# A change to a kernel

A Trainium2 kernel in raw Bass. Each change is traced through the code before it is run; then its result is given, and at the end why.

## The inputs

From the reference program:

~~~python
kernel_name = 'mk_metaformer_d1_conv_nchw1024_568e23'
~~~

The reference program's inputs, by name, type and shape:

~~~text
x: float32 [16, 1024, 12, 16]
L0_conv_cheb: float32 [3, 1024, 1024]
L0_conv_W1: float32 [12]
L0_conv_W2: float32 [16, 12]
L0_conv_W3: float32 [16]
L0_conv_bs: float32 [1, 1024, 1024]
L0_conv_Vs: float32 [1024, 1024]
L0_conv_U1: float32 [1024]
L0_conv_U2: float32 [16, 1024]
L0_conv_U3: float32 [16]
L0_conv_be: float32 [1, 12, 12]
L0_conv_Ve: float32 [12, 12]
L0_conv_Theta: float32 [3, 16, 16]
L0_ffn_W_base: float32 [1024, 1024]
L0_ffn_b_base: float32 [1024]
L0_ffn_gate_W: float32 [10, 1024]
L0_ffn_gate_b: float32 [10]
L0_ffn_lora_down: float32 [10, 4, 1024]
L0_ffn_lora_up: float32 [10, 1024, 4]
~~~

## The kernel

This version passes the check below. Parts that the changes do not touch are left out, as marked.

~~~python
import concourse.bass as bass
from concourse import mybir
from contextlib import ExitStack
B, N, T, F, K = 16, 1024, 12, 16, 3
P = 128
NT = N // P
C = T * F
HC = C // 2
HT = T // 2
KC = K * C
EXP, RANK = 10, 4
GC = EXP + EXP * RANK
# ... lines 13 to 16 left out
X_UP, K_UP = 256.0, 256.0
Y_UP = 32.0
V_UP, SIG_UP = 4096.0, 16384.0
CH_UP = 8192.0
W_UP, Z_UP = 4096.0, 256.0
def metaformer_program(nc, a, out):
    f32, f16, i32, u32 = mybir.dt.float32, mybir.dt.float16, mybir.dt.int32, mybir.dt.uint32
    ALU, ACT, AX = mybir.AluOpType, mybir.ActivationFunctionType, mybir.AxisListType
    ABSMAX = bass.bass_isa.ReduceOp.absmax
    def wait(eng, sem, value):
        if not (isinstance(value, int) and value <= 0):
            eng.wait_ge(sem, value)
    y_d = nc.dram_tensor("y_scratch", (B, P, NT, 2, KC), f16).ap()
    lr_d = nc.dram_tensor("lr_scratch", (B, 48, 2, N), f16).ap()
    x2_d = nc.dram_tensor("x2_scratch", (B, N, C), f32).ap()
# ... lines 32 to 35 left out
    with root:
        def make(stack):
            def sb(name, shape, dt=f32):
                return stack.enter_context(nc.sbuf_tensor(name, shape, dt))
            def ps(name, shape, dt=f32):
                return stack.enter_context(nc.psum_tensor(name, shape, dt))
# ... lines 42 to 53 stand in the diff
            for _ in range(3):
                link(nc.vector.scalar_tensor_tensor(half, guess, -0.5, guess, ALU.mult, ALU.mult))
                link(nc.vector.tensor_tensor(half, half, v, ALU.mult))
                link(nc.vector.scalar_tensor_tensor(guess, half, 1.5, guess, ALU.add, ALU.mult))
        NEWTON = 12
# ... lines 59 to 61 left out
        p2 = rsb("p2", [P, 8])
        rp2 = rsb("rp2", [P, 8])
        fac = rsb("fac", [P, 8])
        s_rootc = rsem("s_rootc")
        THETA, W1, W2, W3, VS, CHEB, WB, GD = range(8)
        mid = ExitStack()
        with mid:
            msb, mps, msem = make(mid)
            cheb = msb("cheb", [P, K, NT, N])
            vt = msb("vt_split", [P, 2, NT, N], f16)
            with ExitStack() as st:
                sb, ps, sem = make(st)
                amax = sb("amax", [P, 8])
                am_all = sb("am_all", [P, 8])
                vmax = sb("vmax", [P, NT])
# ... lines 77 to 85 left out
                thr = sb("thr", [HC, K, F])
                w2r = sb("w2r", [HC, 48])
                w3r = sb("w3r", [HC, 1])
                iw = sb("iw", [T, 16])
# ... lines 90 to 93 left out
                xr = sb("xr", [HC, 2, N])
                junk = sb("junk", [HC, N], f16)
                sm = sb("sm", [HC, 2, 2])
                sm2 = sb("sm2", [HC, 2])
                nmean = sb("nmean", [HC, 2])
# ... lines 99 to 103 left out
                rs = sb("rs", [HC, 2])
                nmr = sb("nmr", [HC, 2])
# ... lines 106 to 109 left out
                xt = sb("xt", [HC, 2, 2, 2, N], f16)
# ... lines 111 to 118 left out
                etr = sb("etr", [T, 2, HT, F])
                er = sb("er", [HC, 2, 16])
                kf = sb("kf", [HC, 2, K, T, F])
                kx = sb("kx", [HC, 2, 2, 2, KC], f16)
                klf = sb("klf", [HC, 2, P])
                kl = sb("kl", [HC, 2, 2, 2, P], f16)
                mh = sb("mh", [112, 512], f16)
                lrt = sb("lrt", [112, N], f16)
                yt = sb("yt", [P, 2, 2, KC], f16)
                p_y = ps("p_y", [P, 2, 2, 512])
                p_t = ps("p_t", [P, 2, 512])
                p_s = ps("p_s", [P, 512])
                p_e = ps("p_e", [P, 512])
# ... lines 132 to 143 left out
                with nc.Block() as block:
                    @block.sync
                    def _(sp):
                        sp.dma_start(xf[:, 0], x_b[0]).then_inc(s_x[0], 16)
                        sp.dma_start(ua[:, :, :], a["ua"].rearrange("(t p) c -> p t c", p=P)).then_inc(s["c"], 16)
                        for dst, src in ((ident, "ident"), (lrm, "lrm"), (sel_t, "sel_t"), (sel_u3, "sel_u3"), (sel_f, "sel_f"),
                                         (thr, "thr"), (w2r, "w2r"), (w3r, "w3r"), (iw, "iw"), (be, "be"), (vet, "vet")):
                            d = dst[:, :, :] if len(dst.shape) == 3 else dst[:, :]
                            sp.dma_start(d, a[src]).then_inc(s["c"], 16)
                        sp.dma_start(xf[:, 1], x_b[1]).then_inc(s_x[1], 16)
                        def step(i, par, p, load):
                            if load:
# ... lines 156 to 167 stand in the diff
                            step(2 * d + 1, 1, 2 * d, True)
                        step(B - 2, 0, B - 3, True)
                        step(B - 1, 1, B - 2, False)
                        step(None, 0, B - 1, False)
                        sp.wait_ge(s["lrst"], 32 * B)
                        for h in range(2):
                            sp.wait_ge(s_yst[h], 16 * B * NT // 2)
                    @block.gpsimd
                    def _(pool):
                        nc.gpsimd.memset(ones[:, :], 1.0 / N).then_inc(s_rootc, 1)
                        nc.gpsimd.memset(amax[:, :], 0.0).then_inc(s_rootc, 1)
# ... lines 179 to 199 stand in the diff
                            x_low(2 * d + 1, 1)
                            pool.wait_ge(s["wmax"], d)
                            pool.dma_start(wstage[:, :], a["wt"].rearrange("(t p) o -> t p o", p=P)[d + 1]).then_inc(s["w"], 16)
                        x_low(B - 2, 0)
# ... lines 204 to 207 left out
                        nc.gpsimd.partition_all_reduce(am_all[:, CHEB:8], amax[:, CHEB:8], P, ABSMAX).then_inc(s["allC"], 1)
                    @block.vector
                    def _(dve):
                        def linker(sem_):
                            count = [0]
                            def link(ins):
                                count[0] += 1
                                ins.then_inc(sem_, 1)
                                dve.wait_ge(sem_, count[0])
                            return link
                        def powers(link, lo, hi):
                            link(nc.vector.tensor_scalar(am_all[:, lo:hi], am_all[:, lo:hi], 1e-30, None, ALU.max))
                            link(nc.vector.tensor_scalar(p2[:, lo:hi].bitcast(u32), am_all[:, lo:hi].bitcast(u32), 0x7F800000,
                                                         None, ALU.bitwise_and))
                            link(nc.vector.reciprocal(rp2[:, lo:hi], p2[:, lo:hi]))
                        dve.wait_ge(s["c"], 16 * 12)
                        dve.wait_ge(s_rootc, 5)
                        nc.vector.tensor_reduce(amax[0:HC, THETA:THETA + 1], thr[:, :, :], AX.XY, ALU.max,
                                                apply_absolute_value=True).then_inc(s["aA"], 1)
                        nc.vector.tensor_copy(amax[0:T, W1:W1 + 1], iw[:, 12:13]).then_inc(s["aA"], 1)
                        nc.vector.tensor_reduce(amax[0:HC, W2:W2 + 1], w2r[:, :], AX.X, ALU.max,
                                                apply_absolute_value=True).then_inc(s["aA"], 1)
                        nc.vector.tensor_copy(amax[0:HC, W3:W3 + 1], w3r[:, :]).then_inc(s["aA"], 1)
                        dve.wait_ge(s["uas"], 1)
                        nc.vector.tensor_scalar(uas[:, :], p_s[0:HC, 0:18], float(N), None, ALU.mult).then_inc(s["uasc"], 1)
                        dve.wait_ge(s["allA"], 1)
                        link = linker(s["pA"])
# ... lines 235 to 242 left out
                        def lr_low(p, h):
                            if p is None:
                                return
                            dve.wait_ge(s["lrh"], 2 * p + h + 1)
                            wait(dve, s["lrst"], 32 * p)
                            nc.vector.scalar_tensor_tensor(lrt[:, 512 * h:512 * h + 512], p_t[0:112, h, :], 1.0 / (X_UP * K_UP),
                                                           mh[:, :], ALU.mult, ALU.subtract).then_inc(s["lrl"], 1)
                        def y_low(p, t):
                            if p is None:
                                return
                            dve.wait_ge(s["yh"], 8 * p + t + 1)
                            nc.vector.scalar_tensor_tensor(
                                yt[:, t % 2, 1, :].rearrange("p (h c) -> p h c", h=2), p_y[:, t % 2, :, 0:KC // 2],
                                Y_UP / (X_UP * K_UP), yt[:, t % 2, 0, :].rearrange("p (h c) -> p h c", h=2),
                                ALU.mult, ALU.subtract).then_inc(s["yl"], 1)
                        def tables(part, d):
                            if part == 1:
                                dve.wait_ge(s["cheb"], 16 * K)
                                nc.vector.tensor_reduce(chmax[:, bass.ts(d, 1)], cheb[:, :, :, :].rearrange("p k t j -> p (k t j)")
                                                        [:, bass.ts(d, K * NT * N // 8)], AX.X, ALU.max,
                                                        apply_absolute_value=True).then_inc(s["chmax"], 1)
                            else:
# ... lines 265 to 296 stand in the diff
                                                    ALU.mult).then_inc(s["qs"], 1)
# ... lines 298 to 374 stand in the diff
                        dve.wait_ge(s["chmax"], 8)
                        nc.vector.tensor_reduce(amax[:, CHEB:CHEB + 1], chmax[:, :], AX.X, ALU.max).then_inc(s["aC"], 1)
                        dve.wait_ge(s["wmax"], 8)
                        nc.vector.tensor_reduce(amax[:, WB:WB + 1], wmax[:, :], AX.X, ALU.max).then_inc(s["aC"], 1)
                        dve.wait_ge(s["allC"], 1)
                        link = linker(s["pC"])
                        powers(link, CHEB, 8)
                        link(nc.vector.tensor_scalar(fac[:, 2:3], rp2[:, CHEB:CHEB + 1], CH_UP, None, ALU.mult))
                        link(nc.vector.scalar_tensor_tensor(fac[:, 3:4], p2[:, CHEB:CHEB + 1], 1.0 / (CH_UP * Y_UP),
                                                            p2[:, THETA:THETA + 1], ALU.mult, ALU.mult))
                    @block.scalar
                    def _(act):
                        def lr_high(p, h):
                            if p is None:
                                return
                            act.wait_ge(s["lr"], 2 * p + h + 1)
                            wait(act, s["lrl"], 2 * p + h)
                            nc.scalar.activation(mh[:, :], p_t[0:112, h, :], ACT.Copy, scale=lrm[0:112, 0:1]).then_inc(s["lrh"], 1)
                        def y_high(p, t):
                            if p is None:
                                return
                            act.wait_ge(s["y"], 8 * p + t + 1)
                            wait(act, s_yst[t % 2], 64 * p + 16 * (t // 2))
# ... lines 398 to 451 stand in the diff
                    def _(pe):
                        def lr(p, pp, h):
                            n = 0
                            for half in range(2):
                                for w, m in ((0, 0), (0, 1), (1, 0)):
                                    last = nc.tensor.matmul(p_t[:, h, :], kl[:, pp, w, half, :], xt[:, pp, m, half, 512 * h:512 * h + 512],
                                                            start=(n == 0), stop=(n == 5))
                                    n += 1
                            last.then_inc(s["lr"], 1)
                        def y(p, pp, t):
                            if p is None:
                                return
                            wait(pe, s["yl"], 8 * p + t - 1)
                            n = 0
                            for half in range(2):
                                for w, m in ((0, 0), (0, 1), (1, 0)):
                                    for c in range(2):
                                        last = nc.tensor.matmul(p_y[:, t % 2, c, 0:KC // 2], xt[:, pp, w, half, t * P:(t + 1) * P],
                                                                kx[:, pp, m, half, c * (KC // 2):(c + 1) * (KC // 2)],
                                                                start=(n == 0), stop=(n == 5))
                                    n += 1
                            last.then_inc(s["y"], 1)
                        def transposes(i, par, r):
                            if r >= 2:
                                pe.wait_ge(s["cp"], 4 * i + r - 1)
                            h, q = r // 2, r % 2
                            for t in range(4):
# ... lines 479 to 484 stand in the diff
                                if isinstance(i, int):
                                    pe.wait_ge(s_x[par], 16 * (i // 2) + 16)
                                else:
                                    pe.wait_ge(s_x[par], 16 * d + 16)
                                if p is not None:
# ... lines 490 to 495 stand in the diff
                                        last = nc.tensor.matmul(p_s[0:HC, 64 * h:64 * h + 18], xf[:, par, t, h * HC:(h + 1) * HC], ua[:, t, :],
                                                                start=(t == 0), stop=(t == NT - 1))
                                last.then_inc(s["q"], 1)
                                transposes(i, par, 2)
                                transposes(i, par, 3)
                            if p is not None:
                                pe.wait_ge(s["kll"], p + 1)
                                pe.wait_ge(s["xtl"], p + 1)
                                if i is not None:
                                    pe.wait_ge(s["cp"], 4 * i + 3)
                                lr(p, pp, 0)
                                if i is not None:
# ... lines 508 to 515 stand in the diff
                                for h in range(2):
                                    nc.tensor.matmul(p_e[0:F, 0:T], qs[:, h, 0:F], sel_u3[:, h, :], start=(h == 0), stop=(h == 1))
# ... lines 518 to 540 stand in the diff
                        for t in range(NT):
                            last = nc.tensor.matmul(p_s[0:HC, 0:18], ones[:, 0:HC], ua[:, t, :], start=(t == 0), stop=(t == NT - 1))
                        last.then_inc(s["uas"], 1)
# ... lines 544 to 546 left out
            with ExitStack() as st:
                sb, ps, sem = make(st)
                bst = sb("bs_tile", [P, 2, NT, P])
                lr = sb("lr", [P, 2, N], f16)
                z = sb("z", [P, NT, P])
                sig = sb("sig", [P, 2, 2, NT, P], f16)
                et2 = sb("e_t", [P, N])
# ... lines 554 to 602 left out
                with nc.Block() as block:
                    @block.sync
                    def _(sp):
                        def load_lr(b):
                            sp.dma_start(lr[0:48, :, :], lr_d[b]).then_inc(s_lr, 16)
                        def load_bs(j):
                            sp.dma_start(bst[:, j % 2], a["bs"][j % NT]).then_inc(s_bs[j % 2], 16)
                        def store(b, j):
                            wait(sp, s_x2, 8 * b + j + 1)
                            sp.dma_start(x2_b[b, :, j], x2t[:, j % 2]).then_inc(s_st[j % 2], 16)
                        def begin():
                            sp.wait_ge(s_lrpad, 1)
# ... lines 615 to 617 left out
                        def slot(b, j, first, last):
# ... lines 619 to 621 left out
                            if more:
                                wait(sp, s_z, 16 * b + 2 * j + 2)
# ... lines 624 to 821 left out
        with ExitStack() as st:
# ... lines 823 to 879 left out
            with nc.Block() as block:
# ... lines 881 to 939 left out
                        def link(ins):
                            links[0] += 1
                            ins.then_inc(s["f"], 1)
                            dve.wait_ge(s["f"], links[0])
# ... lines 944 to 1028 left out
                def _(act):
                    def prepare():
                        act.wait_ge(s["f"], 1)
                        act.wait_ge(s["c"], 16 * 5)
                        nc.scalar.activation(gx[:, 0], gst[:, :, :], ACT.Copy, scale=fc[:, 1:2]).then_inc(s["gh"], 1)
                    def w_high(lo, hi):
                        for t in range(lo, hi):
                            act.wait_ge(s_w[t // 4], 16)
                            nc.scalar.activation(wx[:, 0, t], wst[:, t], ACT.Copy, scale=fc[:, 0:1]).then_inc(s["wh"], 1)
                    def step(g, par, pg):
                        peeled = isinstance(g, int) and g == 0
                        def evac(t):
                            wait(act, s["o"], 8 * pg + t + 1)
                            wait(act, s_out[t % 4], 32 * pg + 16 * (t // 4))
                            nc.scalar.activation(ob[:, t % 4, :], p_o[:, t % 4, 0:TOK], ACT.Copy, scale=fc[:, 2:3]).then_inc(s["oev"], 1)
                        def z_high(h):
# ... lines 1045 to 1048 left out
                            nc.scalar.activation(zx[:, par, 0, 4 * h:4 * h + 4], zc[:, 4 * h:4 * h + 4], ACT.Copy, scale=Z_UP).then_inc(s["zh"], 1)
# ... lines 1050 to 1055 left out
                        if g is not None:
                            act.wait_ge(s["xc"], g + 1)
                            wait(act, s["sqs"], g)
                            nc.scalar.activation(sq3[:, :, :], zc[:, :, :], ACT.Square).then_inc(s["sq"], 1)
# ... lines 1060 to 1075 left out
                def _(pe):
                    def step(g, par, pg):
                        def gate():
                            pe.wait_ge(s["zl"], 2 * pg + 2)
                            for q in range(TG):
                                for c in range(NT):
                                    for w, m in ((0, 0), (0, 1), (1, 0)):
                                        last = nc.tensor.matmul(p_g[0:HC, q, 0:GC], zx[:, 1 - par, w, c, q * HC:(q + 1) * HC], gx[:, m, c],
                                                                start=(c == 0 and w == 0 and m == 0), stop=(c == NT - 1 and w == 1))
                            last.then_inc(s["gate"], 1)
                        def base(t):
                            wait(pe, s["oev"], 8 * pg + t - 3)
                            for c in range(NT):
                                for w, m in ((0, 0), (0, 1), (1, 0)):
                                    nc.tensor.matmul(p_o[:, t % 4, 0:TOK], wx[:, w, c, t * P:(t + 1) * P], zx[:, 1 - par, m, c],
                                                     start=(c == 0 and w == 0 and m == 0), stop=False)
                        def lora(t):
                            nc.tensor.matmul(p_o[:, t % 4, 0:TOK], upt[:, t * P:(t + 1) * P], hwt[:, :], start=False,
                                             stop=True).then_inc(s["o"], 1)
                        if pg is not None:
                            if isinstance(pg, int) and pg == 0:
                                pe.wait_ge(s["gl"], 1)
                            gate()
                            if isinstance(pg, int) and pg == 0:
                                pe.wait_ge(s["upl"], 1)
                                pe.wait_ge(s["wl"], NT)
                            base(0)
                        if g is not None:
                            pe.wait_ge(s["sum"], g + 1)
                            nc.tensor.matmul(p_m[:, 0:TOK], ones[:, :], sums3[:, :], start=True, stop=True).then_inc(s["mean"], 1)
                        if pg is not None:
                            base(1)
                            pe.wait_ge(s["hw"], pg + 1)
                            wait(pe, s["hwt"], pg)
                            for q in range(TG):
                                last = nc.tensor.transpose(p_h[:, q * HC:(q + 1) * HC], hw[:, q, :], ident[0:HC, 0:HC])
                            last.then_inc(s["hwtr"], 1)
                            base(2)
# ... lines 1114 to 1125 stand in the diff
                    pairs(pe, step, lambda: None)
def kernel(**inputs):
    import numpy as np
    import concourse.bacc as _bacc
# ... lines 1130 to 1134 left out
    sel_u3 = np.zeros((T, F, T), f4)
    for t in range(T):
        sel_u3[t, :, t] = g["U3"]
    lay = {
        "x": g["x"],
        "cheb": g["cheb"].reshape(K, NT, P, N).transpose(2, 0, 1, 3),
        "bs": g["bs"][0].reshape(NT, P, NT, P).transpose(2, 1, 0, 3),
        "vst": g["Vs"].T,
        "ua": np.concatenate([g["U2"].T, g["U1"][:, None], np.zeros((N, 1), f4)], 1),
# ... lines 1144 to 1146 left out
        "thr": np.tile(g["Theta"].transpose(1, 0, 2), (HT, 1, 1)),
        "w2r": np.tile(W2t, (HT, 4)),
        "w3r": np.tile(g["W3"][:, None], (HT, 1)),
# ... lines 1150 to 1172 left out
~~~

## The check

Each version is built for the chip and then run in the instruction-level simulator with its race detector on. The run must end, and the outputs must be finite and agree with the reference within bounds. A version can fail by a data race, a semaphore race, a deadlock, NaN or inf, wrong values, a read of memory that it has not written, or a refusal by the build. The simulator fills memory that was never written with NaN and refuses most reads of bytes that still belong to an earlier tile. The race detector takes semaphore waits and drains, with what follows from them, as order. Queue order serves between TensorE's matmuls and transposes, except in the row-tile case below; on another engine it does not order a compute instruction's write after an earlier compute instruction's read, whatever the distance. It also counts as data races, when nothing orders them, two engines on one PSUM bank and 32-partition quadrant, reads included; two matmuls from different row tiles of one tiling mode into one bank and quadrant; and two Pool instructions in which different Q7 cores both read or both write the same 16 partitions, the cores being counted from each operand's start partition. A wait on an engine's compute instruction covers its earlier compute instructions. Most reads of SBUF or PSUM bytes last written under another tensor's name are refused, padding included.

## Change 1, to the kernel above

~~~diff
--- before.py
+++ after.py
@@ -42,12 +42,15 @@
             def sem(name):
                 return stack.enter_context(nc.semaphore(name))
             return sb, ps, sem
-        def newton_rsqrt(dve, var, scale, v, bits, guess, half, chain, base, eps):
-            k = [base]
+        def newton_rsqrt(dve, var, scale, v, bits, guess, half, chain, base, eps, between=()):
+            k, n = [base], [0]
             def link(ins):
-                k[0] = k[0] + 1
+                k[0], n[0] = k[0] + 1, n[0] + 1
                 ins.then_inc(chain, 1)
                 dve.wait_ge(chain, k[0])
+                for after, work in between:
+                    if after == n[0]:
+                        work()
             link(nc.vector.tensor_scalar(v, var, scale, eps, ALU.mult, ALU.add))
             link(nc.vector.tensor_scalar(bits.bitcast(u32), v.bitcast(u32), 1, None, ALU.logical_shift_right))
             link(nc.vector.tensor_scalar(guess.bitcast(i32), bits.bitcast(i32), -1.0, 1597463007.0, ALU.mult, ALU.add))
@@ -156,12 +159,13 @@
                                 sp.wait_ge(s["tr"], 4 * i)
                                 sp.dma_start(xf[:, 1 - par], x_b[i + 1]).then_inc(s_x[1 - par], 16)
                             if p is not None:
-                                sp.wait_ge(s["lrl"], 2 * p + 2)
-                                for g in range(2):
-                                    sp.dma_start(lr_d[p, :, g], lrt[64 * g:64 * g + 48, :]).then_inc(s["lrst"], 16)
                                 for t in range(NT):
                                     sp.wait_ge(s["yl"], 8 * p + t + 1)
                                     sp.dma_start(y_d[p, :, t], yt[:, t % 2, :, :]).then_inc(s_yst[t % 2], 16)
+                                    if t == 4:
+                                        sp.wait_ge(s["lrl"], 2 * p + 2)
+                                        for g in range(2):
+                                            sp.dma_start(lr_d[p, :, g], lrt[64 * g:64 * g + 48, :]).then_inc(s["lrst"], 16)
                         step(1, 1, 0, True)
                         with sp.Fori(1, B // 2 - 1) as d:
                             step(2 * d, 0, 2 * d - 1, True)
@@ -179,21 +183,21 @@
                         nc.gpsimd.memset(klf[:, :, :], 0.0).then_inc(s_rootc, 1)
                         nc.gpsimd.memset(rg[:, :], 0.0).then_inc(s_rootc, 1)
                         nc.gpsimd.memset(sgt[:, :], 0.0).then_inc(s_rootc, 1)
-                        pool.dma_start(cheb[:, 1], a["vst"].rearrange("(t p) n -> p t n", p=P)).then_inc(s["vs"], 16)
                         pool.wait_ge(s["aA"], 4)
                         nc.gpsimd.partition_all_reduce(am_all[:, 0:4], amax[:, 0:4], P, ABSMAX).then_inc(s["allA"], 1)
+                        pool.dma_start(cheb[:, 1], a["vst"].rearrange("(t p) n -> p t n", p=P)).then_inc(s["vs"], 16)
                         for k in (0, 2):
                             pool.dma_start(cheb[:, k], a["cheb"][:, k]).then_inc(s["cheb"], 16)
                         pool.dma_start(gstage[:, :, :], a["gt"].rearrange("(t p) e -> p t e", p=P)).then_inc(s["gd"], 16)
-                        pool.wait_ge(s["aB"], 1)
-                        nc.gpsimd.partition_all_reduce(am_all[:, VS:VS + 1], amax[:, VS:VS + 1], P, ABSMAX).then_inc(s["allB"], 1)
                         pool.dma_start(wstage[:, :], a["wt"][P:2 * P, :]).then_inc(s["w"], 16)
                         def x_low(i, par):
                             pool.wait_ge(s["xth"], i + 1)
                             nc.gpsimd.tensor_tensor(xt[:, par, 1], xr[:, :, :], xt[:, par, 0], ALU.subtract).then_inc(s["xtl"], 1)
                         x_low(0, 0)
+                        pool.wait_ge(s["aB"], 1)
+                        nc.gpsimd.partition_all_reduce(am_all[:, VS:VS + 1], amax[:, VS:VS + 1], P, ABSMAX).then_inc(s["allB"], 1)
                         x_low(1, 1)
-                        pool.wait_ge(s["vl"], 1)
+                        pool.wait_ge(s["vl"], NT)
                         pool.dma_start(cheb[:, 1], a["cheb"][:, 1]).then_inc(s["cheb"], 16)
                         with pool.Fori(1, B // 2 - 1) as d:
                             x_low(2 * d, 0)
@@ -265,32 +269,79 @@
                                 dve.wait_ge(s["w"], 16 * NT if isinstance(d, int) else 16 * d)
                                 nc.vector.tensor_reduce(wmax[:, bass.ts(d, 1)], wstage[:, :], AX.X, ALU.max,
                                                         apply_absolute_value=True).then_inc(s["wmax"], 1)
+                        def vs_max(lo, hi):
+                            for t in range(lo, hi):
+                                if t == 0:
+                                    dve.wait_ge(s["vs"], 16)
+                                nc.vector.tensor_reduce(vmax[:, t:t + 1], cheb[:, 1, t, :], AX.X, ALU.max,
+                                                        apply_absolute_value=True).then_inc(s["vmax"], 1)
+                        def vs_scale():
+                            dve.wait_ge(s["vmax"], NT)
+                            nc.vector.tensor_reduce(amax[:, VS:VS + 1], vmax[:, :], AX.X, ALU.max).then_inc(s["aB"], 1)
+                            dve.wait_ge(s["allB"], 1)
+                            link = linker(s["pB"])
+                            powers(link, VS, VS + 1)
+                            link(nc.vector.tensor_scalar(fac[:, 1:2], p2[:, VS:VS + 1], 1.0 / (V_UP * SIG_UP), None, ALU.mult))
+                            link(nc.vector.tensor_scalar(fac[:, 4:5], rp2[:, VS:VS + 1], V_UP, None, ALU.mult))
+                        def v_low(t):
+                            dve.wait_ge(s["vh"], t + 1)
+                            nc.vector.scalar_tensor_tensor(vt[:, 1, t, :], cheb[:, 1, t, :], fac[:, 4:5], vt[:, 0, t, :],
+                                                           ALU.mult, ALU.subtract).then_inc(s["vl"], 1)
+                        def factors(p, pp):
+                            dve.wait_ge(s["erep"], p + 1)
+                            nc.vector.tensor_copy(er[:, :, :], p_e[0:HC, 64:96].rearrange("p (h u) -> p h u", h=2)).then_inc(s["er"], 1)
+                            dve.wait_ge(s["er"], p + 1)
+                            wait(dve, s["klh"], p)
+                            wait(dve, s["kll"], p)
+                            for h in range(2):
+                                nc.vector.tensor_scalar(klf[:, h, 0:48], w2r[:, :], er[:, h, 12:13], None, ALU.mult).then_inc(s["klf"], 1)
+                            nc.vector.tensor_scalar(klf[:, :, 64:112].rearrange("p h (g u) -> p h g u", g=4),
+                                                    er[:, :, 0:12].unsqueeze(2).broadcast_to([HC, 2, 4, T]),
+                                                    w3r[:, 0:1], None, ALU.mult).then_inc(s["klf"], 1)
+                            wait(dve, s["kh"], p)
+                            wait(dve, s["kl"], p)
+                            for h in range(2):
+                                nc.vector.tensor_tensor(kf[:, h], er[:, h, 0:12].unsqueeze(1).unsqueeze(3).broadcast_to([HC, K, T, F]),
+                                                        thr[:, :, :].unsqueeze(2).broadcast_to([HC, K, T, F]), ALU.mult).then_inc(s["kf"], 1)
+                            dve.wait_ge(s["klh"], p + 1)
+                            nc.vector.scalar_tensor_tensor(kl[:, pp, 1], klf[:, :, :], K_UP, kl[:, pp, 0], ALU.mult,
+                                                           ALU.subtract).then_inc(s["kll"], 1)
+                            dve.wait_ge(s["kh"], p + 1)
+                            nc.vector.scalar_tensor_tensor(kx[:, pp, 1], kf[:, :, :, :, :].rearrange("p h k u o -> p h (k u o)"), K_UP,
+                                                           kx[:, pp, 0], ALU.mult, ALU.subtract).then_inc(s["kl"], 1)
                         def step(i, par, p, d):
-                            if i is not None:
-                                dve.wait_ge(s["cp"], 4 * i + 4)
-                                nc.vector.tensor_reduce(sm2[:, :], sm[:, :, :], AX.X, ALU.add).then_inc(s["sm2"], 1)
-                                dve.wait_ge(s["sm2"], i + 1)
-                                wait(dve, s["sq"], 2 * i)
-                                nc.vector.tensor_scalar(nmean[:, :], sm2[:, :], -1.0 / N, None, ALU.mult).then_inc(s["nmean"], 1)
+                            first = isinstance(i, int) and i == 0
+                            second = isinstance(i, int) and i == 1
+                            if p is not None:
+                                factors(p, 1 - par)
                             if i is None:
                                 lr_low(p, 0)
                                 y_low(p, 0)
                                 lr_low(p, 1)
-                                for t in range(1, NT):
+                                y_low(p, 1)
+                                tables(1, 0)
+                                y_low(p, 2)
+                                y_low(p, 3)
+                                tables(0, 0)
+                                for t in range(4, NT):
                                     y_low(p, t)
-                                tables(0, 0)
-                                tables(1, 0)
                                 return
+                            dve.wait_ge(s["cp"], 4 * i + 4)
+                            nc.vector.tensor_reduce(sm2[:, :], sm[:, :, :], AX.X, ALU.add).then_inc(s["sm2"], 1)
+                            dve.wait_ge(s["sm2"], i + 1)
+                            wait(dve, s["sq"], 2 * i)
+                            nc.vector.tensor_scalar(nmean[:, :], sm2[:, :], -1.0 / N, None, ALU.mult).then_inc(s["nmean"], 1)
+                            y_low(p, 0)
                             dve.wait_ge(s["sq"], 2 * i + 2)
                             newton_rsqrt(dve, ss[:, :], 1.0 / N, nv[:, :], nb[:, :], ng[:, :], nh[:, :], s["newt"],
-                                         NEWTON * i, 1e-6)
+                                         NEWTON * i, 1e-6, ((3, lambda: y_low(p, 1)), (9, lambda: y_low(p, 2))))
                             nc.vector.tensor_scalar(rs[:, :], ng[:, :], X_UP, None, ALU.mult).then_inc(s["rs"], 1)
-                            dve.wait_ge(s["rs"], i + 1)
-                            nc.vector.tensor_tensor(nmr[:, :], nmean[:, :], rs[:, :], ALU.mult).then_inc(s["nmr"], 1)
                             dve.wait_ge(s["q"], i + 1)
                             for h in range(2):
                                 nc.vector.scalar_tensor_tensor(qt[:, h, :], uas[:, :], nmean[:, h:h + 1], p_s[0:HC, 64 * h:64 * h + 18],
                                                                ALU.mult, ALU.add).then_inc(s["qt"], 1)
+                            dve.wait_ge(s["rs"], i + 1)
+                            nc.vector.tensor_tensor(nmr[:, :], nmean[:, :], rs[:, :], ALU.mult).then_inc(s["nmr"], 1)
                             dve.wait_ge(s["qt"], 2 * i + 2)
                             wait(dve, s["rg"], i)
                             nc.vector.tensor_tensor(qs[:, :, :], qt[:, :, :], ng[:, :].unsqueeze(2).broadcast_to([HC, 2, 18]),
@@ -298,77 +349,49 @@
                             dve.wait_ge(s["qs"], i + 1)
                             nc.vector.tensor_tensor(dg[:, :, :], sel_f[:, :].unsqueeze(1).broadcast_to([HC, 2, F]),
                                                     qs[:, :, 16:17].broadcast_to([HC, 2, F]), ALU.mult).then_inc(s["dg"], 1)
-                            lr_low(p, 0)
-                            y_low(p, 0)
-                            lr_low(p, 1)
-                            y_low(p, 1)
+                            y_low(p, 3)
+                            if first:
+                                vs_max(0, 4)
                             dve.wait_ge(s["rg"], i + 1)
                             wait(dve, s["prod"], i)
                             nc.vector.tensor_copy(rg[:, 0:32].rearrange("p (a t) -> p a t", a=2)[:, :, 0:T],
                                                   p_e[0:F, 0:32].rearrange("p (a t) -> p a t", a=2)[:, :, 0:T]).then_inc(s["rgs"], 1)
+                            lr_low(p, 0)
+                            y_low(p, 4)
                             dve.wait_ge(s["nmr"], i + 1)
                             for h in range(2):
                                 nc.vector.tensor_scalar(xr[:, h, :], xr[:, h, :], rs[:, h:h + 1], nmr[:, h:h + 1],
                                                         ALU.mult, ALU.add).then_inc(s["v"], 1)
-                            y_low(p, 2)
                             dve.wait_ge(s["prod"], i + 1)
                             wait(dve, s["tanh"], i)
                             nc.vector.tensor_tensor(zt[:, :], p_e[0:T, 32:32 + T], be[:, :], ALU.add).then_inc(s["zt"], 1)
+                            lr_low(p, 1)
+                            y_low(p, 5)
+                            if first:
+                                vs_max(4, NT)
                             dve.wait_ge(s["tanh"], i + 1)
                             wait(dve, s["el"], i)
                             nc.vector.tensor_scalar(sgt[:, 0:T], tht[:, :], 0.5, 0.5, ALU.mult, ALU.add).then_inc(s["sg"], 1)
-                            y_low(p, 3)
+                            y_low(p, 6)
                             dve.wait_ge(s["el"], i + 1)
                             wait(dve, s["eex"], i)
                             nc.vector.tensor_reduce(emx[:, :], p_e[0:T, 48:48 + T], AX.X, ALU.max, negate=True).then_inc(s["emx"], 1)
-                            y_low(p, 4)
+                            if first:
+                                vs_scale()
+                            elif not second:
+                                tables(par, d)
                             dve.wait_ge(s["eex"], i + 1)
                             nc.vector.reciprocal(erc[:, :], esm[:, :]).then_inc(s["erc"], 1)
+                            y_low(p, 7)
                             dve.wait_ge(s["erc"], i + 1)
                             nc.vector.tensor_scalar(et[:, :], eex[:, :], erc[:, 0:1], None, ALU.mult).then_inc(s["et"], 1)
                             dve.wait_ge(s["et"], i + 1)
                             wait(dve, s["erep"], i)
                             nc.vector.tensor_copy(etr[:, :, :, :].rearrange("p h t f -> p (h t) f"),
                                                   et[:, :].unsqueeze(2).broadcast_to([T, T, F])).then_inc(s["etr"], 1)
-                            y_low(p, 5)
-                            dve.wait_ge(s["erep"], i + 1)
-                            nc.vector.tensor_copy(er[:, :, :], p_e[0:HC, 64:96].rearrange("p (h u) -> p h u", h=2)).then_inc(s["er"], 1)
-                            dve.wait_ge(s["er"], i + 1)
-                            wait(dve, s["klh"], i)
-                            wait(dve, s["kll"], i)
-                            for h in range(2):
-                                nc.vector.tensor_scalar(klf[:, h, 0:48], w2r[:, :], er[:, h, 12:13], None, ALU.mult).then_inc(s["klf"], 1)
-                            nc.vector.tensor_scalar(klf[:, :, 64:112].rearrange("p h (g u) -> p h g u", g=4),
-                                                    er[:, :, 0:12].unsqueeze(2).broadcast_to([HC, 2, 4, T]),
-                                                    w3r[:, 0:1], None, ALU.mult).then_inc(s["klf"], 1)
-                            wait(dve, s["kh"], i)
-                            wait(dve, s["kl"], i)
-                            for h in range(2):
-                                nc.vector.tensor_tensor(kf[:, h], er[:, h, 0:12].unsqueeze(1).unsqueeze(3).broadcast_to([HC, K, T, F]),
-                                                        thr[:, :, :].unsqueeze(2).broadcast_to([HC, K, T, F]), ALU.mult).then_inc(s["kf"], 1)
-                            dve.wait_ge(s["klh"], i + 1)
-                            nc.vector.scalar_tensor_tensor(kl[:, par, 1], klf[:, :, :], K_UP, kl[:, par, 0], ALU.mult,
-                                                           ALU.subtract).then_inc(s["kll"], 1)
-                            y_low(p, 6)
-                            dve.wait_ge(s["kh"], i + 1)
-                            nc.vector.scalar_tensor_tensor(kx[:, par, 1], kf[:, :, :, :, :].rearrange("p h k u o -> p h (k u o)"), K_UP,
-                                                           kx[:, par, 0], ALU.mult, ALU.subtract).then_inc(s["kl"], 1)
-                            y_low(p, 7)
-                            if isinstance(i, int) and i == 0:
-                                dve.wait_ge(s["vs"], 16)
-                                nc.vector.tensor_reduce(amax[:, VS:VS + 1], cheb[:, 1], AX.XY, ALU.max,
-                                                        apply_absolute_value=True).then_inc(s["aB"], 1)
-                                dve.wait_ge(s["allB"], 1)
-                                link = linker(s["pB"])
-                                powers(link, VS, VS + 1)
-                                link(nc.vector.tensor_scalar(fac[:, 1:2], p2[:, VS:VS + 1], 1.0 / (V_UP * SIG_UP), None, ALU.mult))
-                                link(nc.vector.tensor_scalar(fac[:, 4:5], rp2[:, VS:VS + 1], V_UP, None, ALU.mult))
-                            elif isinstance(i, int):
-                                dve.wait_ge(s["vh"], 1)
-                                nc.vector.scalar_tensor_tensor(vt[:, 1], cheb[:, 1], fac[:, 4:5], vt[:, 0],
-                                                               ALU.mult, ALU.subtract).then_inc(s["vl"], 1)
-                            else:
-                                tables(par, d)
+                            if second:
+                                for t in range(NT):
+                                    v_low(t)
                         batch_steps(dve, step)
                         dve.wait_ge(s["gd"], 16)
                         nc.vector.tensor_reduce(amax[:, GD:GD + 1], gstage[:, :, :], AX.XY, ALU.max, apply_absolute_value=True).then_inc(s["aC"], 1)
@@ -398,54 +421,61 @@
                             nc.scalar.activation(yt[:, t % 2, 0, :].rearrange("p (h c) -> p h c", h=2),
                                                  p_y[:, t % 2, :, 0:KC // 2], ACT.Copy,
                                                  scale=Y_UP / (X_UP * K_UP)).then_inc(s["yh"], 1)
+                        def x_copy(i, r):
+                            act.wait_ge(s["tr"], 4 * i + r + 1)
+                            h, q = r // 2, r % 2
+                            nc.scalar.activation(xr[:, h, 512 * q:512 * q + 512], p_t[0:HC, q, :], ACT.Copy,
+                                                 accum_out=sm[:, h, q:q + 1]).then_inc(s["cp"], 1)
+                        def factors(p, pp):
+                            act.wait_ge(s["klf"], 3 * p + 3)
+                            nc.scalar.activation(kl[:, pp, 0], klf[:, :, :], ACT.Copy, scale=K_UP).then_inc(s["klh"], 1)
+                            act.wait_ge(s["kf"], 2 * p + 2)
+                            nc.scalar.activation(kx[:, pp, 0], kf[:, :, :, :, :].rearrange("p h k u o -> p h (k u o)"), ACT.Copy,
+                                                 scale=K_UP).then_inc(s["kh"], 1)
                         def step(i, par, p, d):
-                            if i is not None:
-                                wait(act, s["xtl"], i)
-                                for r in range(4):
-                                    act.wait_ge(s["tr"], 4 * i + r + 1)
-                                    h, q = r // 2, r % 2
-                                    nc.scalar.activation(xr[:, h, 512 * q:512 * q + 512], p_t[0:HC, q, :], ACT.Copy,
-                                                         accum_out=sm[:, h, q:q + 1]).then_inc(s["cp"], 1)
                             if i is None:
+                                factors(p, 1 - par)
                                 lr_high(p, 0)
                                 y_high(p, 0)
                                 lr_high(p, 1)
                                 for t in range(1, NT):
                                     y_high(p, t)
                                 return
+                            wait(act, s["xtl"], i)
+                            x_copy(i, 0)
+                            x_copy(i, 1)
+                            if p is not None:
+                                factors(p, 1 - par)
+                            x_copy(i, 2)
+                            x_copy(i, 3)
                             act.wait_ge(s["nmean"], i + 1)
                             for h in range(2):
                                 wait(act, s["sq"], 2 * i + h)
                                 nc.scalar.activation(junk[:, :], xr[:, h, :], ACT.Square, bias=nmean[:, h:h + 1],
                                                      accum_out=ss[:, h:h + 1]).then_inc(s["sq"], 1)
+                                y_high(p, h)
+                            y_high(p, 2)
                             lr_high(p, 0)
-                            y_high(p, 0)
+                            y_high(p, 3)
                             lr_high(p, 1)
-                            y_high(p, 1)
-                            y_high(p, 2)
+                            y_high(p, 4)
                             act.wait_ge(s["zt"], i + 1)
                             wait(act, s["sg"], i)
                             nc.scalar.activation(tht[:, :], zt[:, :], ACT.Tanh, scale=0.5).then_inc(s["tanh"], 1)
-                            y_high(p, 3)
-                            act.wait_ge(s["v"], 2 * i + 2)
-                            wait(act, s["y"], 8 * (i - 1))
-                            nc.scalar.activation(xt[:, par, 0], xr[:, :, :], ACT.Copy).then_inc(s["xth"], 1)
+                            y_high(p, 5)
+                            y_high(p, 6)
                             act.wait_ge(s["emx"], i + 1)
                             wait(act, s["et"], i)
                             nc.scalar.activation(eex[:, :], p_e[0:T, 48:48 + T], ACT.Exp, bias=emx[:, 0:1],
                                                  accum_out=esm[:, :]).then_inc(s["eex"], 1)
-                            y_high(p, 4)
-                            y_high(p, 5)
-                            act.wait_ge(s["klf"], 3 * i + 3)
-                            nc.scalar.activation(kl[:, par, 0], klf[:, :, :], ACT.Copy, scale=K_UP).then_inc(s["klh"], 1)
-                            act.wait_ge(s["kf"], 2 * i + 2)
-                            nc.scalar.activation(kx[:, par, 0], kf[:, :, :, :, :].rearrange("p h k u o -> p h (k u o)"), ACT.Copy,
-                                                 scale=K_UP).then_inc(s["kh"], 1)
-                            y_high(p, 6)
                             y_high(p, 7)
+                            act.wait_ge(s["v"], 2 * i + 2)
+                            wait(act, s["y"], 8 * (i - 1))
+                            nc.scalar.activation(xt[:, par, 0], xr[:, :, :], ACT.Copy).then_inc(s["xth"], 1)
                             if isinstance(i, int) and i == 1:
                                 act.wait_ge(s["pB"], 5)
-                                nc.scalar.activation(vt[:, 0], cheb[:, 1], ACT.Copy, scale=fac[:, 4:5]).then_inc(s["vh"], 1)
+                                for t in range(NT):
+                                    nc.scalar.activation(vt[:, 0, t, :], cheb[:, 1, t, :], ACT.Copy, scale=fac[:, 4:5]).then_inc(s["vh"], 1)
                         act.wait_ge(s["pA"], 10)
                         batch_steps(act, step)
                     @block.tensor
@@ -479,6 +509,12 @@
                                 last = nc.tensor.transpose(p_t[0:HC, q, t * P:(t + 1) * P],
                                                            xf[:, par, 4 * q + t, h * HC:(h + 1) * HC], ident[:, :])
                             last.then_inc(s["tr"], 1)
+                        def replicate(p):
+                            pe.wait_ge(s["etr"], p + 1)
+                            for h in range(2):
+                                last = nc.tensor.matmul(p_e[0:HC, 64 + 16 * h:64 + 16 * h + 16],
+                                                        etr[:, h].rearrange("p t f -> p (t f)"), iw[:, :], start=True, stop=True)
+                            last.then_inc(s["erep"], 1)
                         def step(i, par, p, d):
                             pp = 1 - par
                             if i is not None:
@@ -490,6 +526,9 @@
                                     wait(pe, s["lrl"], 2 * p)
                                 transposes(i, par, 0)
                                 transposes(i, par, 1)
+                            if p is not None:
+                                replicate(p)
+                            if i is not None:
                                 wait(pe, s["qt"], 2 * i)
                                 for h in range(2):
                                     for t in range(NT):
@@ -508,8 +547,8 @@
                                     pe.wait_ge(s["cp"], 4 * i + 4)
                                 lr(p, pp, 1)
                                 pe.wait_ge(s["kl"], p + 1)
-                            y(p, pp, 0)
-                            y(p, pp, 1)
+                            for t in range(5):
+                                y(p, pp, t)
                             if i is not None:
                                 pe.wait_ge(s["dg"], i + 1)
                                 wait(pe, s["er"], i)
@@ -518,23 +557,14 @@
                                 for h in range(2):
                                     last = nc.tensor.matmul(p_e[0:F, 16:16 + T], dg[:, h, :], sel_t[:, h, :], start=(h == 0), stop=(h == 1))
                                 last.then_inc(s["rg"], 1)
-                            y(p, pp, 2)
+                            y(p, pp, 5)
                             if i is not None:
                                 pe.wait_ge(s["rgs"], i + 1)
                                 nc.tensor.matmul(p_e[0:64, 32:32 + T], rg[:, 16:80], rg[:, 0:T], start=True, stop=True).then_inc(s["prod"], 1)
-                            y(p, pp, 3)
+                            y(p, pp, 6)
                             if i is not None:
                                 pe.wait_ge(s["sg"], i + 1)
                                 nc.tensor.matmul(p_e[0:64, 48:48 + T], sgt[:, :], vet[:, :], start=True, stop=True).then_inc(s["el"], 1)
-                            y(p, pp, 4)
-                            y(p, pp, 5)
-                            if i is not None:
-                                pe.wait_ge(s["etr"], i + 1)
-                                for h in range(2):
-                                    last = nc.tensor.matmul(p_e[0:HC, 64 + 16 * h:64 + 16 * h + 16],
-                                                            etr[:, h].rearrange("p t f -> p (t f)"), iw[:, :], start=True, stop=True)
-                                last.then_inc(s["erep"], 1)
-                            y(p, pp, 6)
                             y(p, pp, 7)
                         pe.wait_ge(s_rootc, 5)
                         pe.wait_ge(s["c"], 16 * 12)
@@ -1114,12 +1144,14 @@
                             pe.wait_ge(s["hwt"], pg + 1)
                             for t in range(3):
                                 lora(t)
+                            base(3)
                         if g is not None:
                             pe.wait_ge(s["sqs"], g + 1)
                             pe.wait_ge(s["xc"], g + 1)
                             nc.tensor.matmul(p_m[:, 0:TOK], ones[:, :], sqs3[:, :], start=True, stop=True).then_inc(s["var"], 1)
                         if pg is not None:
-                            for t in range(3, NT):
+                            lora(3)
+                            for t in range(4, NT):
                                 base(t)
                                 lora(t)
                     pe.wait_ge(s["init"], 3)
~~~

### Trace

1. Hunks in order.
 - `newton_rsqrt`: a `between` list and an integer counter `n`.
 - Sync: the `lrt` stores (`lrst`) move behind the `yt` store t == 4.
 - Pool: the `vst` load follows all-reduce A; all-reduce B follows `x_low(0)`; the wait becomes `s["vl"]` >= NT.
 - Vector: `vs_max`, `vs_scale` and `v_low` per t. `factors(p, pp)` moves to the next step. The `y_low`, `lr_low` and `tables` calls move.
 - Scalar: `x_copy` and `factors`; the `xt` copy moves last; `vh` is per t.
 - TensorE: `replicate(p)` one step later; y(0..4) before the `rg` matmuls. Last phase: `base(3)` before `var`, `lora(3)` after.

2. Names. `vmax` is allocated as `[P, NT]`. `s["vmax"]` comes from the left-out semaphore list, so its presence cannot be read here. The sums with `NT`, `K` and `P` keep their shapes.

3. Newton chain. Three links, then 3 x 3, give 12, equal to `NEWTON`. Work runs after links 3 and 9 without touching the chain count. With p None, `y_low` returns. The base 12*i stays right for i = 0, 1 and 15.

4. Late factors: does TensorE still read `kl[:, pp]` or `kx[:, pp]` when they are rewritten? Take i = 5, p = 4, pp = 0. Vector waits `erep` >= 5. `replicate(4)` is issued after all of TensorE step 4, which contains lr(3) and y(3); lr(2) and y(2), the last users of slot 0, are earlier still. A wait on it covers those. Scalar's writes wait `klf` >= 15 and `kf` >= 10, which follow from `erep`. The readers wait `kll` >= 5 and `kl` >= 5, and Vector issued those after `klh` and `kh`. `klf` waits for `klh` and `kll` >= 4, and `kf` for `kh` and `kl` >= 4. Both directions are closed.

5. Bank `p_e`, i = 5. `replicate(4)` waits `etr` >= 5, behind `et`, `erc` and Scalar's `eex` of step 4, so no reader of step 4 remains. Vector reads columns 64:96 after `erep` 5. The `rg` matmuls wait `er` >= 5 as well as `dg` >= 6. `prod` waits `rgs`; `el` waits `sg`, which follows `tanh` and the `zt` read. `eex` waits `emx`, Vector's own read. No two engines meet there.

6. Bank `p_t`. transposes(5, 0) wait `lrl` >= 8, the end of lr(3). lr(4, 0) waits `cp` >= 23 and lr(4, 1) `cp` >= 24. `lr_low` waits `lrh`, so the two readers of a half are ordered. `lr_high(p, 1)` waits `lrl` >= 2p + 1, met by `lr_low(p, 0)`; that also guards `mh`.

7. Bank `p_y` and `yt`. y(t) waits `yl` >= 8p + t - 1, so its slot has been read by t - 2. `y_low` waits `yh`. `y_high` waits for the slot's earlier store, which itself waited for `yl`.

8. Can the middle step hang? Vector starts with factors: `erep` needs only transposes 0 and 1, then `replicate`. Its `klh` and `kh` come from Scalar after x_copy 0 and 1, whose `tr` exist. TensorE's transpose 2 needs only the first copies. Scalar then makes copies 2 and 3; Vector makes `nmean`; Scalar squares half 0 and does `y_high(0)`, needing y(0), whose `kl`, `xtl` and `cp` are all available. Then `sq` is complete and Newton runs. `y_low(1)` and `y_low(2)` need y_high 1 and 2, and store 0 follows `y_low(0)`. y(4) needs `yl` 8p + 3, which is `y_low(2)`; `rg` needs `dg`, issued before `y_low(3)`. `y_low(3)` needs y_high(3), whose `lr_high(p, 0)` needs no new Vector work.

9. Second half. `rgs` follows `rg`. `lr_low(0)` lets `lr_high(1)` and y_high(4) go. y(5) needs `y_low(3)`, so `prod` and `zt` follow; then tanh, `lr_low(1)` and `y_low(5)`. y_high(6) needs store 4, issued before sync waits `lrl` >= 2p + 2. y_high(7) needs store 5, which follows `lr_low(1)` and `y_low(5)`, both already issued. `emx`, `eex`, `erc`, `y_low(7)`, `et` and `etr` close the step. No cycle.

10. Step 0: `vs_scale` waits `allB`, which stands behind Pool's `x_low(0)`, and that waits `xth` 1. Scalar's `xth` now follows `eex`, which needs `emx`, and `emx` precedes `vs_scale`. So `xth` comes, then `xtl`, then all-reduce B after `aB`. The suspected cycle is absent. `vmax` reaches 8 before the final reduction, and pB ends at 3 + 2 = 5, as Scalar waits.

11. `cheb[:, 1]` reload: Pool waits `vl` >= 8. v_low(7) waited `vh` 8, so both engines' reads are covered. Vector needs `cheb` 48 first at step 3 or in `tables(1, 0)`, after step 1 has ended. `wstage` is first loaded earlier, but `w` counts are the same; part 0 at d = 1 waits 16.

12. Same-engine hazards on Vector: `rs`, `nmr`, `qt`, `er` and `erc` are rewritten after own-semaphore waits (`sm2`, `newt`, `er`) that cover earlier reads. `nmr` reads `nmean` after the Newton waits and `rs` after `rs` >= i + 1. Scalar rewrites `xr` after `xtl` >= i, which implies `xth` and so its own read. `xt[:, par]` is rewritten after `y` >= 8(i - 1), enough for y(i - 2).

13. Final trip: `factors(15, 1)` matches `replicate(15)`. `tables(0, 0)` waits `w` 128, whose last load lies in left-out Pool lines that need at most `wmax` 7, by count; it comes from steps before. `lrst` totals 32*B and each `yst` 64*B, unchanged.

14. Last phase: `base(3)` waits `oev` >= 8pg, the evacuations of the previous step, issued there in full. It opens bank slot 3, and `lora(3)` closes it before `base(7)`. The `var` matmul goes to `p_m`, another tensor. The order of TensorE keeps the accumulation intact.

15. Weighing: the riskiest access is the rewriting of `kl` and `kx` in the step that consumes them, closed by `erep` >= p + 1. The all-reduce moved behind `x_low(0)` is closed by `emx` standing before `vs_scale`. What remains is the unseen `s["vmax"]`. The forecast is a pass.

Verdict before the run: it passes the check (chance of passing: 88 in 100).

### Result

The version passed the check.

## Why change 1 passed

A near version deadlocked:

~~~text
DeadlockException: Deadlock detected!
simulate(): machine quiescent with 40 timeline(s) still parked — deadlock:
  core 0 I-1072: parked on SemWait { wait: SyncWait { sync_type: semaphore, id: 166, ant_name: Some("s1_ystore0"), wait_mode: sem_ge_imm, wait_value: Some(16), wait_reg: None }, receive_overhead_ns: 8 }
  core 0 I-1536: parked on SemWait { wait: SyncWait { sync_type: semaphore, id: 163, ant_name: Some("s1_yl"), wait_mode: sem_ge_imm, wait_value: Some(3), wait_reg: None }, receive_overhead_ns: 29 }
  core 0 I-361: parked on SemWait { wait: SyncWait { sync_type: semaphore, id: 155, ant_name: Some("s1_xth"), wait_mode: sem_ge_im
~~~

From that version to this one:

~~~diff
--- before.py
+++ after.py
@@ -160,10 +160,11 @@
                                 sp.dma_start(xf[:, 1 - par], x_b[i + 1]).then_inc(s_x[1 - par], 16)
                             if p is not None:
-                                sp.wait_ge(s["lrl"], 2 * p + 2)
-                                for g in range(2):
-                                    sp.dma_start(lr_d[p, :, g], lrt[64 * g:64 * g + 48, :]).then_inc(s["lrst"], 16)
                                 for t in range(NT):
                                     sp.wait_ge(s["yl"], 8 * p + t + 1)
                                     sp.dma_start(y_d[p, :, t], yt[:, t % 2, :, :]).then_inc(s_yst[t % 2], 16)
+                                    if t == 4:
+                                        sp.wait_ge(s["lrl"], 2 * p + 2)
+                                        for g in range(2):
+                                            sp.dma_start(lr_d[p, :, g], lrt[64 * g:64 * g + 48, :]).then_inc(s["lrst"], 16)
                         step(1, 1, 0, True)
                         with sp.Fori(1, B // 2 - 1) as d:
~~~

The easiest break is the store order against the new Scalar order. Scalar now runs `y_high(p, 2)` before `lr_high(p, 0)`, and `y_high(p, 2)` waits `s_yst[0]` at `64 * p + 16`, which is the store of t = 0.

In the near version sync first waited `s["lrl"]` at `2 * p + 2`. That count needs both `lr_high` calls, which stood behind the store it was holding back. The message, which is cut off before any wait on `lrl`, fits the ring at p = 0: a wait on `s1_ystore0` for 16, likely Scalar's, and one on `s1_yl` for 3, likely TensorE's y(4), whose `8 * p + t - 1` is 3. The `s1_xth` wait is likely Pool's `x_low`, a consequence.

Here the `lrl` wait stands under `if t == 4`, after the stores of t = 0 to 4. `y_high(p, 2)`, `y_high(p, 4)` and `y_high(p, 6)` need only the stores of t = 0, 2 and 4, and `y_high(p, 5)` that of t = 3. `y_high(p, 7)` needs the store of t = 5, behind the `lrl` wait. That wait is met because Scalar issues `lr_high(p, 1)` before `y_high(p, 4)`, and Vector issues `lr_low(p, 1)` before `y_low(p, 5)`. The rule comes from the code's waits and each queue's program order; the printed part of the message agrees with the ring but does not show sync's wait.

On a chip. No chip run of this version is shown, and a pass in the simulator leaves that open.

The trace in hindsight. Steps 8 and 9 decided it. Step 8 lets store 0 follow `y_low(0)`, and step 9 places store 4 before the `lrl` wait and `lr_low(1)` before `y_low(5)`. Step 15 named other accesses as riskiest and left this ring out of the weighing, though the steps had closed it.

The pass settles the doubt in step 2 about `s["vmax"]`. Step 13 rested on left-out Pool lines: the printed lines issue seven `wstage` loads, and the eighth is not printed. Step 14 rested partly on Scalar lines of the last phase that are not printed. The pass shows that neither stopped the simulated run.

To carry over. When stores and the producers that reuse their slots are reordered on different queues, check at each slot-reuse wait that the store it needs is not queued behind a wait whose increment needs, directly or through other engines, work that comes later on the waiting engine.
